# A change to a kernel

A Trainium2 kernel in raw Bass. Each change is traced through the code before it is run; then its result is given, and at the end why.

## The inputs

The reference program's inputs, by name, type and shape:

~~~text
x: float32 [3125, 256]
src: int32 [103125]
dst: int32 [103125]
edge_attr_8: float32 [103125, 8]
edge_weight: float32 [103125]
L0_gnn_Wq: float32 [256, 256]
L0_gnn_Wk: float32 [256, 256]
L0_gnn_Wv: float32 [256, 256]
L0_gnn_Wo: float32 [256, 256]
L0_ffn_router_w1: float32 [256, 128]
L0_ffn_router_b1: float32 [128]
L0_ffn_router_w2: float32 [128, 6]
L0_ffn_router_b2: float32 [6]
L0_ffn_expert_w1: float32 [6, 256, 256]
L0_ffn_expert_b1: float32 [6, 256]
L0_ffn_expert_w2: float32 [6, 256, 256]
L0_ffn_expert_b2: float32 [6, 256]
L0_ffn_expert_w3: float32 [6, 256, 256]
L0_ffn_expert_b3: float32 [6, 256]
L1_gnn_weight: float32 [256, 256]
L1_gnn_attn_l: float32 [4, 64]
L1_gnn_attn_r: float32 [4, 64]
L1_ffn_Wr: float32 [256, 8]
L1_ffn_br: float32 [8]
L1_ffn_W1: float32 [8, 256, 256]
L1_ffn_b1: float32 [8, 256]
L1_ffn_g1: float32 [8, 256]
L1_ffn_be1: float32 [8, 256]
L1_ffn_m1: float32 [8, 256]
L1_ffn_v1: float32 [8, 256]
L1_ffn_W2: float32 [8, 256, 256]
L1_ffn_b2: float32 [8, 256]
L1_ffn_g2: float32 [8, 256]
L1_ffn_be2: float32 [8, 256]
L1_ffn_m2: float32 [8, 256]
L1_ffn_v2: float32 [8, 256]
L1_ffn_Wo: float32 [8, 256, 256]
L1_ffn_bo: float32 [8, 256]
L2_gnn_W: float32 [2, 128, 256]
L2_gnn_b: float32 [2, 128]
L2_gnn_a: float32 [2, 256]
L2_ffn_weight: float32 [256, 256]
L2_ffn_bias: float32 [256]
L3_gnn_W: float32 [256, 256]
L3_gnn_b: float32 [256]
L3_ffn_gamma: float32 [256]
L3_ffn_beta: float32 [256]
L3_ffn_Wr: float32 [256, 8]
L3_ffn_br: float32 [8]
L3_ffn_W1: float32 [8, 256, 512]
L3_ffn_b1: float32 [8, 512]
L3_ffn_W2: float32 [8, 512, 256]
L3_ffn_b2: float32 [8, 256]
~~~

## The kernel

This version passes the check below. Parts that the changes do not touch are left out, as marked.

~~~python
import concourse.bass as bass
from concourse import mybir
from contextlib import ExitStack
fp32 = mybir.dt.float32
i32 = mybir.dt.int32
bf16 = mybir.dt.bfloat16
ALU = mybir.AluOpType
ACT = mybir.ActivationFunctionType
AX = mybir.AxisListType
P = 128
N = 3125
F = 256
E = 103125
TILES = -(-N // P)
# ... lines 15 to 22 left out
    def sb(self, name, shape, dt=fp32):
        return self.ctx.enter_context(self.nc.sbuf_tensor(f"{self.name}_{name}", shape, dt))
    def ps(self, name, shape, dt=fp32):
        return self.ctx.enter_context(self.nc.psum_tensor(f"{self.name}_{name}", shape, dt))
    def sem(self, name):
        self.sems.append(self.nc.alloc_semaphore(f"{self.name}_{name}"))
        return self.sems[-1]
# ... lines 30 to 37 left out
    return bass.IndirectOffsetOnAxis(ap=ap, axis=0)
# ... lines 39 to 46 left out
        ident = s.sb("ident", [P, P])
        w = s.sb("w", [P, 2, row])
        bias = s.sb("bias", [P, row]) if bias_dram is not None else None
# ... lines 50 to 59 left out
        prod = s.sb("prod", [P, F]) if dots else None
# ... lines 61 to 64 left out
            same = s.sb("same", [P, 2, 2, P])
# ... lines 66 to 82 left out
        stored = [s.sem(f"stored{v}") for v in range(2)]
# ... lines 84 to 281 left out
MIX = 4
def moe_phase(nc, name, ident_dram, left, right, x_dram, mixed_dram, out_dram, router, gate, w1, hidden_act, w2, w3, b3,
              beside, inner_norm=None):
    Ex, _, H = w1.shape
    MB = H // P
# ... lines 287 to 290 left out
    with ExitStack() as ctx:
        s = Scope(nc, ctx, name)
        ident = s.sb("ident", [P, P])
# ... lines 294 to 316 left out
        score = s.sb("score", [P, TILES, MIX])
# ... lines 318 to 331 left out
        acc = s.sb("acc", [P, GROUP, F])
        before = s.sb("before", [P, Ex, Ex])
# ... lines 334 to 340 left out
        total = s.sb("total", [P, TILES])
        if gate != "softmax":
            sel = s.sb("sel", [P, TILES, Ex])
            over = s.sb("over", [P, TILES, Ex, Ex])
            same = s.sb("same", [P, TILES, Ex, Ex])
# ... lines 346 to 369 left out
        shifted = s.sem("shifted")
# ... lines 371 to 380 left out
        stored = s.sem("stored")
# ... lines 382 to 408 left out
        with nc.Block() as block:
# ... lines 410 to 448 left out
            def _(act):
# ... lines 450 to 453 left out
                for g in range(GROUPS):
# ... lines 455 to 470 left out
                    if routed:
                        for i, (t0, t1) in enumerate(halves):
                            act.wait_ge(router_hidden, 2 * g + i + 1)
                            act.activation(rh[:, t0 * P:t1 * P], pA[:, i, 0:(t1 - t0) * P], ACT.Relu,
                                           bias=rb1[:, 0:1]).then_inc(router_act, 1)
# ... lines 476 to 710 left out
SLABS = 3
ROW = F + 4
TARGET_ROW, CHOICE, AHEAD, SHARE = F, F + 1, F + 2, F + 3
def sparse_moe_phase(nc, name, ident_dram, before_dram, x_dram, out_dram, sorted_dram, router, gate, w1, act_1, b1,
                     w2, b2, w3, b3, inner_norm=None, slab=None, clear=None):
    Ex, _, H = w1.shape
    MB = H // P
# ... lines 718 to 720 left out
    BLOCKS = TILES + Ex
# ... lines 722 to 727 left out
    with ExitStack() as ctx:
        s = Scope(nc, ctx, name)
        ident = s.sb("ident", [P, P])
# ... lines 731 to 766 left out
        prior = s.sb("prior", [P, Ex, Ex])
# ... lines 768 to 771 left out
        over_all = s.sb("over", [P, GROUP, Ex, Ex])
        same_all = s.sb("same", [P, GROUP, Ex, Ex])
# ... lines 774 to 786 left out
        ends = s.sb("ends", [P, Ex])
# ... lines 788 to 796 left out
        rows_of = s.sb("rows_of", [P, Ex], i32)
        total = s.sb("total", [P, 1], i32)
# ... lines 799 to 807 left out
        numbered_all = s.sb("numbered", [P, GROUP, Ex])
# ... lines 809 to 844 left out
        shifted = s.sem("shifted")
# ... lines 846 to 862 left out
        pool_waited = s.sem("pool_waited")
# ... lines 864 to 871 left out
        weights = [(wa[:, e], w1[e].rearrange("(k p) n -> p k n", p=P)) for e in range(Ex)]
# ... lines 873 to 885 left out
        def blocks_of(eng, run, loaded=None):
            for e in range(Ex):
# ... lines 888 to 890 left out
                first = eng.value_load(first_block[0:1, e:e + 1], min_val=0, max_val=BLOCKS - 1)
# ... lines 892 to 903 left out
        with nc.Block() as block:
            @block.sync
            def _(sp):
# ... lines 907 to 961 left out
                sp.wait_ge(weights_loaded, 16 * len(weights))
# ... lines 963 to 967 left out
            def _(pool):
# ... lines 969 to 978 left out
                pool.sem_inc(xs_turned, 1)
                pool.sem_inc(plain_ready, 1)
                pool.sem_inc(xs_read, 1)
                pool.dma_start(primed[:], ident_dram[0:1, :]).then_inc(ys_stored, 16)
                def wait_apart(sem, value):
                    pool.wait_ge(sem, value)
                    pool.sem_inc(pool_waited, 1)
# ... lines 986 to 1002 left out
                pool.sem_inc(all_added, 1)
            @block.scalar
            def _(act):
                act.wait_ge(pool_set, 1)
                act.wait_ge(const_loaded, 16 * len(consts))
                def exponentials(g):
                    for i in range(exps):
                        act.wait_ge(shifted, exps * g + i + 1)
                        act.activation(ex_all[:, 0:size(g)], z2_all[:, 0:size(g)], ACT.Exp).then_inc(exp_ready, 1)
                for step in range(PARTS + 1):
                    if step < PARTS:
                        n = size(step)
                        for i in range(norms):
                            act.wait_ge(var_ready, norms * step + i + 1)
                            act.activation(std[:, 0:n], mv[:, 0:n, 1], ACT.Sqrt, bias=epsb[:, 0:1]).then_inc(std_ready, 1)
                    if step > 0 and (not slab or step == PARTS - 2):
                        exponentials(step - 1)
                    if step < PARTS:
# ... lines 1021 to 1023 left out
                        act.activation(all_xT[:, :, 0:n * P].rearrange("p k (t n) -> p t k n", n=P),
                                       pX[:, 0:2 * n * P].rearrange("p (t k n) -> p t k n", k=2, n=P),
                                       ACT.Copy).then_inc(xT_ready, 1)
                        if routed:
                            for i, (t0, t1) in enumerate(halves(step)):
                                act.wait_ge(router_hidden, HALVES[step] + i + 1)
                                act.activation(rh[:, t0 * P:t1 * P], pA[i][:, 0:(t1 - t0) * P], ACT.Relu,
                                               bias=rb1[:, 0:1]).then_inc(router_act, 1)
# ... lines 1032 to 1034 left out
                act.wait_ge(weights_loaded, 16 * len(weights))
                act.wait_ge(plan_ready, 1)
                def run(e, b):
                    for j in range(HID):
                        act.wait_ge(hidden_product, b * HID + (j + 1))
                        if j < MB:
                            to, bias = h1[:, j, :], ha[:, e, j:j + 1]
                        else:
                            to, bias = h2[:, j - MB, :], hb[:, e, j - MB:j - MB + 1]
                        act.activation(to, pA[j][:, 0:PAIR], act_1, bias=bias).then_inc(hidden_ready, 1)
                blocks_of(act, run)
            @block.tensor
            def _(pe):
# ... lines 1048 to 1124 left out
                def turn():
# ... lines 1126 to 1153 left out
                pe.wait_ge(weights_loaded, 16 * len(weights))
# ... lines 1155 to 1159 left out
            def _(dve):
                def norm(g):
# ... lines 1162 to 1164 left out
                    for i in range(norms):
# ... lines 1166 to 1178 left out
                        if i == 1:
                            dve.drain()
                            every = [P, n, F]
                            mine = xn[:, of_part(g), 0:F]
# ... lines 1183 to 1188 left out
                def choose(g):
                    mine, n = of_part(g), size(g)
                    wide, pairs = [P, n, Ex], [P, n, Ex, Ex]
                    z, z2, ex, top, both = (v[:, 0:n] for v in (z_all, z2_all, ex_all, top_all, both_all))
                    over, same, numbered = (v[:, 0:n] for v in (over_all, same_all, numbered_all))
# ... lines 1194 to 1199 left out
                    for i in range(exps):
                        dve.tensor_reduce(top, z, AX.X, ALU.max)
                        dve.drain()
                        dve.tensor_tensor(z2, z, over_experts(top), ALU.subtract).then_inc(shifted, 1)
# ... lines 1204 to 1245 left out
                def put(g):
                    mine, n = of_part(g), size(g)
# ... lines 1248 to 1359 left out
                def weigh(e):
                    number_of = side[:, :, TARGET_ROW - F]
                    dve.tensor_scalar(outside[:], number_of, 0.0, beyond[:, 0:1], ALU.is_equal, ALU.mult)
                    dve.tensor_scalar(inside[:], number_of, -1.0, float(NP - 1), ALU.mult, ALU.add)
                    dve.tensor_scalar(is_first[:], side[:, :, CHOICE - F:CHOICE - F + 1], float(e), None, ALU.is_equal)
# ... lines 1365 to 1381 left out
                dve.tensor_scalar(aimed[:], beyond[:, 0:1].to_broadcast([P, 2]), float(NP - 1), None, ALU.add)
                dve.drain()
                dve.wait_ge(weights_loaded, 16 * len(weights))
# ... lines 1385 to 1387 left out
def ffn0(nc, a, x, out, by_expert, clear):
    p = "L0_ffn_"
    sparse_moe_phase(nc, "ffn0", a["ident"], a["before"], x, out, by_expert[0:6 * REGION, :],
                     (a[p + "router_w1"], a[p + "router_b1"], a[p + "router_w2"], a[p + "router_b2"]),
                     "softmax_top2_softmax", a[p + "expert_w1"], ACT.Relu, a[p + "expert_b1"],
                     a[p + "expert_w2"], a[p + "expert_b2"], a[p + "expert_w3"], a[p + "expert_b3"], clear=clear)
def ffn1(nc, a, left, right, x, mixed, out, beside):
    p = "L1_ffn_"
    moe_phase(nc, "ffn1", a["ident"], left, right, x, mixed, out, (a[p + "Wr"], a[p + "br"]), "softmax", a[p + "W1"],
              [(ACT.Relu, *(a[p + n + str(i)] for n in ("b", "g", "be", "m", "v"))) for i in (1, 2)],
              a[p + "W2"], a[p + "Wo"], a[p + "bo"], beside)
def ffn3(nc, a, x, slab, out, by_expert):
    p = "L3_ffn_"
    sparse_moe_phase(nc, "ffn3", a["ident"], a["before"], x, out, by_expert, (a[p + "Wr"], a[p + "br"]),
                     "top2_softmax", a[p + "W1"], ACT.Gelu, a[p + "b1"], None, None, a[p + "W2"], a[p + "b2"],
# ... lines 1403 to 1409 stand in the diff
N_EXTRA, EXTRA_BASE = 0, 1
NODE, START, DEGREE, TARGET = 0, 1, 2, 3
EDGE_ROWS = -(-E // P)
BUCKETS = P
HEADS = 8
HD = F // HEADS
MSG = HEADS * (HD + 1)
STATE = MSG + HEADS
EDGE = 1 + HEADS
BIG = 1e30
SCALE = float(HD) ** 0.5
ALL_BODIES = TILES * MAIN + 2 * SETS + SETS
def find_edges(nc, s, perm, edges_dram, edges):
    slot = s.sb("edge_slot", [P, SLOTS])
# ... lines 1424 to 1427 left out
    def gather(pool):
        pool.iota(slot[:], [[1, SLOTS]], base=0, channel_multiplier=0, allow_small_or_imprecise_dtypes=True)\
            .then_inc(slot_set, 1)
        for k in range(TILES):
            pool.indirect_dma_start(out=edges[:, k].rearrange("p s c -> p (s c)"), out_offset=None, in_=edges_dram,
                                    in_offset=rows_at(perm[:, k, START:START + 1])).then_inc(edges_loaded[k // GROUP], 16)
    def compute(dve, g):
        if g == 0:
            dve.tensor_copy(degree[:], perm[:, 0:TILES, DEGREE])
            dve.wait_ge(slot_set, 1)
            dve.drain()
        mine = slice(g * GROUP, (g + 1) * GROUP)
        dve.tensor_tensor(pen[:], slot[:].rearrange("p (a s) -> p a s", a=1).to_broadcast([P, GROUP, SLOTS]),
                          degree[:, mine].rearrange("p (t a) -> p t a", a=1).to_broadcast([P, GROUP, SLOTS]), ALU.is_ge)
        dve.drain()
# ... lines 1443 to 1448 stand in the diff
        dve.drain()
    return gather, compute
def front_phase(nc, name, a, ends_dram, keys_dram, order_dram, perm, counts, natural, place, main_bodies, edges, kv_dram,
                q_dram):
    with ExitStack() as ctx:
        s = Scope(nc, ctx, name)
        before = s.sb("before", [P, P])
        ones = s.sb("ones", [P, P])
        apart = s.sb("apart", [P, P])
        shift = s.sb("shift", [P, P])
        corner = s.sb("corner", [P, P])
        ends = s.sb("ends", [P, EDGE_ROWS], i32)
        endsf = s.sb("endsf", [P, EDGE_ROWS])
# ... lines 1462 to 1475 left out
        run = s.sb("run", [P, BUCKETS, TILES])
        keys = run[:].bitcast(i32).rearrange("p b k -> p (b k)").rearrange("p (k b) -> p k b", b=P)
        mine = s.sb("mine", [P, BUCKETS])
        total = s.sb("total", [P, BUCKETS])
# ... lines 1480 to 1489 left out
        ident = s.sb("ident", [P, P])
# ... lines 1491 to 1499 left out
        og = [s.sb(f"og{v}", [P, GROUP, 3 * MSG]) for v in range(2)]
        p_order = s.ps("p_order", [P, 512])
        p_next, p_count = p_order[:, 0:P], p_order[:, P:3 * P]
        tp = s.ps("tp", [P, 3 * 512])
# ... lines 1504 to 1528 left out
        stored = [s.sem(f"stored{v}") for v in range(2)]
# ... lines 1530 to 1532 left out
        with nc.Block() as block:
            @block.sync
            def _(sp):
                sp.dma_start(ends[:], across(ends_dram, EDGE_ROWS)).then_inc(ends_loaded, 16)
# ... lines 1537 to 1539 left out
                sp.dma_start(ident[:], a["ident"]).then_inc(const_loaded, 16)
# ... lines 1541 to 1550 left out
            def _(pool):
# ... lines 1552 to 1576 left out
                pool.partition_all_reduce(most[:], degf[:], P, bass.bass_isa.ReduceOp.max).then_inc(most_ready, 1)
# ... lines 1578 to 1580 left out
            def _(act):
                def deviate(g):
                    act.wait_ge(var_ready, g + 1)
                    act.activation(std[:], mv[:, :, 1], ACT.Sqrt, bias=epsb[:, 0:1]).then_inc(std_ready, 1)
                def copy_turned(g):
# ... lines 1586 to 1588 left out
                    act.activation(xT[g % 2][:].rearrange("p t k n -> p (t k n)"), tp[:, 0:2 * GROUP * P],
                                   ACT.Copy).then_inc(xT_ready, 1)
                def take(g, t):
                    at = g * GROUP + t
                    act.wait_ge(product_ready, at + 1)
                    if t == 0 and g >= 2:
                        act.wait_ge(stored[g % 2], 32 * (g // 2))
                    to = og[g % 2][:, t, :].rearrange("p (h d) -> p h d", d=HD + 1)
                    act.activation(to[:, :, 0:HD], po[at % 2][:, 0:3 * F].rearrange("p (h d) -> p h d", d=HD),
                                   ACT.Copy).then_inc(tile_out, 1)
# ... lines 1599 to 1602 left out
                for g in range(GROUPS):
# ... lines 1604 to 1616 left out
                    act.dma_start(rows(kv_dram, g, GROUP * P), og[g % 2][:, :, 0:2 * MSG]).then_inc(stored[g % 2], 16)
                    act.dma_start(rows(q_dram, g, GROUP * P), og[g % 2][:, :, 2 * MSG:3 * MSG]).then_inc(stored[g % 2], 16)
                for v in range(2):
                    act.wait_ge(stored[v], 32 * len(range(v, GROUPS, 2)))
            @block.tensor
            def _(pe):
                def turn(g):
# ... lines 1624 to 1667 left out
            def _(dve):
# ... lines 1669 to 1743 left out
                dve.scalar_tensor_tensor(offset[:], offset[:], -1.0, total[:], ALU.add, ALU.subtract)
# ... lines 1745 to 1747 left out
                for g in range(GROUPS):
# ... lines 1749 to 1754 left out
                    dve.tensor_reduce(rankf[:, tiles_of(g)], of.rearrange("p b k -> p k b"), AX.X, ALU.add)
# ... lines 1756 to 1770 left out
                dve.tensor_scalar(workf[:, 0:TILES], most[:], float(R - 1), float(R), ALU.add, ALU.max)
                dve.drain()
                dve.tensor_scalar(workf[:, TILES:ALL_TILES], workf[:, TILES:ALL_TILES], float(R - 1), None, ALU.add)
# ... lines 1774 to 1776 left out
                dve.tensor_scalar(bodies[:], bodies[:], R.bit_length() - 1, None, ALU.logical_shift_right)
                dve.drain()
                table = counts[:].rearrange("p (k c) -> p k c", c=2)
                dve.tensor_scalar(main_bodies[:], bodies[:, 0:TILES], float(MAIN), None, ALU.min)
                dve.tensor_scalar(table[:, :, N_EXTRA], bodies[0:1, :], float(MAIN), 0.0, ALU.subtract, ALU.max)
# ... lines 1782 to 1784 left out
                dve.tensor_tensor_scan(sumf[0:1, :], onesf[0:1, 0:ALL_TILES], workf[0:1, :], 0.0, ALU.mult, ALU.add)
                dve.drain()
                dve.tensor_tensor(sumf[0:1, :], sumf[0:1, :], workf[0:1, :], ALU.subtract)
                dve.drain()
                dve.tensor_copy(table[:, :, EXTRA_BASE], sumf[0:1, :])
                dve.drain().then_inc(done, 1)
                dve.wait_ge(done, 1)
                scale(4)
                for g in range(GROUPS):
                    mark_unused(dve, g)
def attention_phase(nc, name, a, perm, main_bodies, edges, kv_dram, q_dram, state_dram):
    with ExitStack() as ctx:
        s = Scope(nc, ctx, name)
        q = s.sb("q", [P, TILES, MSG])
# ... lines 1799 to 1808 stand in the diff
        ones = s.sb("ones", [P, TILES])
        ends = s.sb("ends", [P, TILES])
        past = all_got[:].rearrange("p s r f -> p (s r f)")[:, 0:ALL_BODIES * TILES]\
# ... lines 1812 to 1862 stand in the diff
                def wait_apart(sem, value):
# ... lines 1864 to 1925 stand in the diff
                    dve.tensor_scalar(groups[:], groups[:], SETS.bit_length() - 1, None, ALU.logical_shift_right)
                    dve.tensor_reduce(tile[:], past[:], AX.X, ALU.add)
                    dve.drain()
                    dve.tensor_tensor(past[:], past[:], over(main_bodies[:], every, "p (a t) -> p a t", a=1), ALU.mult)
                    dve.drain()
                    dve.tensor_reduce(turn[:], past[:], AX.X, ALU.add)
# ... lines 1932 to 2002 stand in the diff
        record = s.sb("record", [P, 4], i32)
        own = s.sb("own", [P, MSG])
        state = s.sb("state", [P, STATE])
        edgef = s.sb("edgef", [P, 1])
        endf = s.sb("endf", [P, 1])
        edge = s.sb("edge", [P, 1], i32)
        taken = s.sb("taken", [P, 1])
        pen = s.sb("pen", [P, 1])
        one_edge = s.sb("one_edge", [P, EDGE], i32)
        row = s.sb("row", [P, 2 * MSG])
        prod = s.sb("prod", [P, MSG])
        score = s.sb("score", [P, 2, HEADS])
        top = s.sb("top", [P, HEADS])
# ... lines 2016 to 2022 left out
        shifted = s.sem("shifted")
        weight_ready = s.sem("weight_ready")
        tile_done = s.sem("tile_done")
        stored = s.sem("stored")
        pool_waited = s.sem("pool_waited")
        def slots(eng, body):
            total = eng.value_load(counts[0:1, (ALL_TILES - 1) * 2 + EXTRA_BASE:(ALL_TILES - 1) * 2 + EXTRA_BASE + 1],
                                   min_val=0, max_val=E)
            with eng.If(total > 0):
                with eng.Fori(0, TILES) as t:
                    n = eng.value_load(counts[0:1, bass.ds(t * 2 + N_EXTRA, 1)], min_val=0, max_val=E)
                    base = eng.value_load(counts[0:1, bass.ds(t * 2 + EXTRA_BASE, 1)], min_val=0, max_val=E)
                    with eng.If(n > 0):
                        body(t, n, base)
        with nc.Block() as block:
            @block.gpsimd
            def _(pool):
                def tile(t, n, base):
                    pool.wait_ge(record_ready, t + 1)
                    pool.sem_inc(pool_waited, 1)
                    pool.indirect_dma_start(out=own[:], out_offset=None, in_=q_dram,
                                            in_offset=rows_at(record[:, NODE:NODE + 1])).then_inc(own_loaded, 16)
                    pool.dma_start(state[:], state_dram[bass.ds(t * P, P), :]).then_inc(state_loaded, 16)
                    with pool.Fori(0, n * R) as i:
                        at = base * R + i + 1
                        pool.wait_ge(edge_ready, at)
                        pool.sem_inc(pool_waited, 1)
                        pool.indirect_dma_start(out=one_edge[:], out_offset=None, in_=edges_dram,
                                                in_offset=rows_at(edge[:, 0:1])).then_inc(edge_loaded, 16)
                        pool.wait_ge(edge_loaded, at * 16)
                        pool.sem_inc(pool_waited, 1)
# ... lines 2054 to 2056 left out
                    pool.sem_inc(pool_waited, 1)
                    pool.dma_start(state_dram[bass.ds(t * P, P), :], state[:]).then_inc(stored, 16)
                    pool.wait_ge(stored, t * 16 + 16)
                slots(pool, tile)
            @block.scalar
            def _(act):
                def tile(t, n, base):
                    with act.Fori(0, n * R) as i:
                        at = base * R + i + 1
                        act.wait_ge(shifted, at)
                        act.activation(weight[:].rearrange("p a h -> p (a h)"), score[:].rearrange("p a h -> p (a h)"),
                                       ACT.Exp).then_inc(weight_ready, 1)
                slots(act, tile)
            @block.vector
            def _(dve):
                sums = state[:, 0:MSG].rearrange("p (h d) -> p h d", h=HEADS)
                peak = state[:, MSG:STATE]
                def over(ap, n):
                    return ap.rearrange("p (h a) -> p h a", a=1).to_broadcast([P, HEADS, n])
                def tile(t, n, base):
# ... lines 2077 to 2086 left out
                    with dve.Fori(0, n * R) as i:
# ... lines 2088 to 2108 left out
                        dve.drain().then_inc(shifted, 1)
# ... lines 2110 to 2144 left out
DENSE = 22
LATE = TILES - DENSE
# ... lines 2147 to 2150 left out
def find_slots(nc, s, natural, links_dram, slots, cell_at, cell_of):
# ... lines 2152 to 2157 left out
    late = slice(DENSE, TILES)
# ... lines 2159 to 2163 left out
    source = s.sb("source", [P, LATE, SLOTS])
# ... lines 2165 to 2232 left out
def add_cells(s, tables, cell_at, cell_of, rounds):
    added = [[s.sem(f"cells_added{j}_{t}") for t in range(LATE)] for j in range(2)]
    pool_waited = s.sem("cells_waited")
    def run(pool):
        issued = [0, 0]
        for i, j in rounds:
            for t in range(LATE):
                if issued[j] > 0:
                    pool.wait_ge(added[j][t], issued[j] * 16)
                    pool.sem_inc(pool_waited, 1)
# ... lines 2243 to 2246 left out
        for j in range(2):
            for t in range(LATE):
                if issued[j] > 0:
                    pool.wait_ge(added[j][t], issued[j] * 16)
                    pool.sem_inc(pool_waited, 1)
    return run
def table_phase(nc, name, a, slots, count_rows, weight_slabs, xt_dram, left, right_rows, beside):
# ... lines 2254 to 2260 left out
    with ExitStack() as ctx:
        s = Scope(nc, ctx, name)
        ident = s.sb("ident", [P, P])
# ... lines 2264 to 2302 left out
        with nc.Block() as block:
            @block.sync
            def _(sp):
                sp.dma_start(ident[:], a["ident"]).then_inc(const_loaded, 16)
# ... lines 2307 to 2320 left out
            def _(pool):
                pool.iota(iota[:], [[1, P]], base=0, channel_multiplier=0, allow_small_or_imprecise_dtypes=True)
                pool.drain().then_inc(pool_set, 1)
                pool.sem_inc(pairs_summed, AHEAD)
                pool.sem_inc(row_read, 1)
                pool.sem_inc(row_stored, 16)
                pool.sem_inc(slab_stored, 32)
# ... lines 2328 to 2335 left out
            def _(dve):
# ... lines 2337 to 2346 left out
                def pick(i):
                    dve.tensor_copy(picked[:], slots[:, :, bass.ds(i * 2, 2), :]).then_inc(slots_picked, 1)
# ... lines 2349 to 2397 left out
            def _(act):
                def read(i, v):
                    act.wait_ge(slab_stored, i * 16 + 16)
                    for c in range(CHUNKS):
# ... lines 2402 to 2405 left out
                        act.activation(weight_slab[v][:, :, at].rearrange("p n (b r) -> p n b r", b=2),
                                       of[:, BOTH:2 * BOTH], ACT.Copy).then_inc(pairs_read, 1)
# ... lines 2408 to 2413 left out
                act.sem_inc(pairs_read, 2)
                all_pairs(act, read)
def spill_phase(nc, name, perm, counts, src_dram, weight_dram, count_table, weight_table):
    with ExitStack() as ctx:
# ... lines 2418 to 2426 left out
        edge = s.sb("edge", [P, 1], i32)
        source = s.sb("source", [P, 1], i32)
# ... lines 2429 to 2438 left out
        pool_waited = s.sem("pool_waited")
        def rows_at(ap):
            return bass.IndirectOffsetOnAxis(ap=ap, axis=0)
        def slots(eng, body):
            total = eng.value_load(counts[0:1, (ALL_TILES - 1) * 2 + EXTRA_BASE:(ALL_TILES - 1) * 2 + EXTRA_BASE + 1],
                                   min_val=0, max_val=E)
# ... lines 2445 to 2451 left out
        with nc.Block() as block:
            @block.gpsimd
            def _(pool):
                def tile(t, n, base):
                    with pool.Fori(0, n * R) as i:
                        at = base * R + i + 1
                        pool.wait_ge(edge_ready, at)
                        pool.sem_inc(pool_waited, 1)
# ... lines 2460 to 2515 left out
def edge_phase(nc, name, h, number, cells_of, x_dram, out_dram):
    HEADS = 2
    HD = F // HEADS
# ... lines 2519 to 2521 left out
    BLOCKS = -(-TILES // PASSES)
    BANKS = -(-BLOCKS * HEADS // PER)
    passes = [(b, min(b + BLOCKS, TILES)) for b in range(0, TILES, BLOCKS)]
    with ExitStack() as ctx:
# ... lines 2526 to 2533 left out
        fade = s.sb("fade", [P, TILES, HEADS])
        steep = [s.sb(f"steep{v}", [P, BLOCKS * P]) for v in range(HEADS)]
        edge = [s.sb(f"edge{v}", [P, BLOCKS * P]) for v in range(HEADS)]
# ... lines 2537 to 2540 left out
        fade_ready = s.sem("fade_ready")
# ... lines 2542 to 2553 left out
        out_ready = s.sem("out_ready")
        stored = s.sem("stored")
        def rows_of(dram, b0, b1):
            return dram[b0 * P:b1 * P, :].rearrange("(k p) n -> p k n", p=P)
        with nc.Block() as block:
# ... lines 2559 to 2579 left out
            def _(act):
                act.activation(fade[:], h[:, :, F + HEADS:F + 2 * HEADS], ACT.Exp, scale=-0.2).then_inc(fade_ready, 1)
                act.wait_ge(rows_ready, 1)
                for n, (b0, b1) in enumerate(passes):
                    w = (b1 - b0) * P
                    with act.Fori(0, GROUPS) as g:
                        for k in range(GROUP):
# ... lines 2587 to 2589 left out
                            for v in range(HEADS):
                                act.wait_ge(exps_used, (g * GROUP + (n * TILES + k)) * HEADS + (v + 1))
                                act.activation(steep[v][:, 0:w], number[:, v, b0 * P:b1 * P], ACT.Exp, scale=-0.8,
                                               bias=minus[:, bass.ds(g * GROUP + k, 1), v]).then_inc(exps_ready, 1)
# ... lines 2594 to 2686 left out
def build_program(nc, a, out):
    def dram(name, shape, dt=fp32):
        return nc.dram_tensor(name, shape, dt, kind="Internal").ap()
    ident = a["ident"]
    order = dram("order", (NP, 4), i32)
    kv, q = dram("kv", (NP, 2 * MSG)), dram("q", (NP, MSG))
    state = dram("state", ((TILES + 1) * P, STATE))
# ... lines 2694 to 2700 left out
    with nc.sbuf_tensor("perm", [P, ALL_TILES, 4], i32) as perm, \
            nc.sbuf_tensor("counts", [1, ALL_TILES * 2], i32) as counts, \
            nc.sbuf_tensor("main_bodies", [P, TILES], fp32) as main_bodies, \
            nc.sbuf_tensor("place", [P, TILES], i32) as place, \
            nc.sbuf_tensor("natural", [P, TILES, 2], i32) as natural:
        with nc.sbuf_tensor("edges", [P, TILES, SLOTS, EDGE], i32) as edges:
# ... lines 2707 to 2714 left out
        with nc.sbuf_tensor("cell_at", [P, 2, LATE, SLOTS], i32) as cell_at, \
                nc.sbuf_tensor("cell_of", [P, 2, LATE, SLOTS], fp32) as cell_of:
            with nc.sbuf_tensor("zeros", [P, 640], fp32) as zeros:
                ffn0(nc, a, xs[1], xs[2], by_expert, (zeros, late_rows))
            with nc.sbuf_tensor("left", [P, TILES, F + 8], fp32) as left, \
                    nc.sbuf_tensor("right", [P, TILES, F + 8], fp32) as right:
                with nc.sbuf_tensor("slots", [P, 3, SLOT_TILES, SLOTS], fp32) as slots:
# ... lines 2722 to 2729 left out
        with nc.sbuf_tensor("h", [P, TILES, F + 4], fp32) as h, nc.sbuf_tensor("number", [P, 2, NP], fp32) as number:
# ... lines 2731 to 2733 left out
    with nc.sbuf_tensor("x6", [P, TILES, F], fp32) as x6, nc.sbuf_tensor("hw", [P, TILES, F], fp32) as hw, \
            nc.sbuf_tensor("slabs", [P, SLABS, TILES * P], fp32) as slabs:
        projection_phase(nc, "ffn2", ident, xs[5], [a["L2_ffn_weight"]], [], res_dram=xs[5],
                         bias_dram=a["L2_ffn_bias"], rows_to=x6)
        projection_phase(nc, "hw", ident, None, [a["L3_gnn_W"]], [], kept=x6, rows_to=hw,
                         ahead=[(slabs[:, j, :], weight_slabs[j, :, :]) for j in range(SLABS)])
# ... lines 2740 to 2782 left out
~~~

## The check

Each version is built for the chip and then run in the instruction-level simulator with its race detector on. The run must end, and the outputs must be finite and agree with the reference within bounds. A version can fail by a data race, a semaphore race, a deadlock, NaN or inf, wrong values, a read of memory that it has not written, or a refusal by the build. The simulator fills memory that was never written with NaN and refuses most reads of bytes that still belong to an earlier tile.

## Change 1, to the kernel above

~~~diff
--- before.py
+++ after.py
@@ -1403,7 +1403,6 @@
                      inner_norm=(a[p + "gamma"], a[p + "beta"]), slab=slab)
 R = 8
 SETS = 4
-LAG = 2
 SLOTS = 64
 MAIN = SLOTS // R
 ALL_TILES = TILES + 3
@@ -1443,6 +1442,7 @@
         dve.tensor_scalar(pen[:], pen[:], -BIG, None, ALU.mult)
         dve.drain()
         dve.wait_ge(edges_loaded[g], 16 * GROUP)
+        dve.tensor_copy(edges[:].bitcast(fp32)[:, mine, :, 0], edges[:, mine, :, 0])
         bias = edges[:].bitcast(fp32)[:, mine, :, 1:EDGE]
         dve.tensor_tensor(bias, bias, pen[:].rearrange("p t (s a) -> p t s a", a=1).to_broadcast([P, GROUP, SLOTS, HEADS]),
                           ALU.add)
@@ -1799,10 +1799,11 @@
         all_got = s.sb("got", [P, SETS, R, 2 * MSG])
         got = [all_got[:, k] for k in range(SETS)]
         index = [s.sb(f"index{k}", [P, R], i32) for k in range(SETS)]
-        prod = s.sb("prod", [P, R, HEADS, HD])
+        prod = [s.sb(f"prod{v}", [P, R, HEADS, HD + 1]) for v in range(2)]
         score = [s.sb(f"score{v}", [P, R + 1, HEADS]) for v in range(2)]
-        keep = [s.sb(f"keep{k}", [P, HEADS]) for k in range(SETS)]
-        acc = s.sb("acc", [P, TILES + 1, STATE])
+        out = [s.sb(f"out{k}", [P, STATE]) for k in range(SETS)]
+        peak = [out[k][:, MSG:STATE] for k in range(SETS)]
+        faded = [s.sb(f"faded{v}", [P, MSG]) for v in range(2)]
         ident = s.sb("ident", [P, P])
         scaled = s.sb("scaled", [P, P])
         number = s.sb("number", [P, ALL_BODIES])
@@ -1812,51 +1813,63 @@
             .rearrange("p (b t) -> p b t", t=TILES)
         tile = s.sb("tile", [P, ALL_BODIES])
         turn = s.sb("turn", [P, ALL_BODIES])
-        tile_of = s.sb("tile_of", [P, LAG + ALL_BODIES], i32)
+        first = s.sb("first", [P, ALL_BODIES])
         piece_of = s.sb("piece_of", [P, ALL_BODIES], i32)
-        done_at = s.sb("done_at", [P, TILES], i32)
+        tile_of = s.sb("tile_of", [P, ALL_BODIES], i32)
         groups = s.sb("groups", [P, 1], i32)
-        p_msg = [s.ps(f"p_msg{k}", [P, 512]) for k in range(SETS)]
-        p_q = [s.ps(f"p_q{v}", [P, 512]) for v in range(2)]
+        p_out = [s.ps(f"p_out{k}", [P, 512]) for k in range(SETS)]
+        p_stage = [s.ps(f"p_stage{v}", [P, 512]) for v in range(2)]
+        p_q = [p_stage[v][:, 0:MSG] for v in range(2)]
+        p_bias = [p_stage[v][:, MSG:MSG + R * HEADS] for v in range(2)]
+        p_index = [p_stage[v][:, MSG + R * HEADS:MSG + R * EDGE] for v in range(2)]
         p_weight = [s.ps(f"p_weight{v}", [P, 512]) for v in range(2)]
         const_loaded = s.sem("const_loaded")
         scaled_ready = s.sem("scaled_ready")
         number_set = s.sem("number_set")
         plan_ready = s.sem("plan_ready")
+        all_stored = s.sem("all_stored")
         q_loaded = s.sem("q_loaded")
-        index_ready = s.sem("index_ready")
+        pool_waited = s.sem("pool_waited")
+        index_ready = [s.sem(f"index_ready{k}") for k in range(SETS)]
         gathered = [s.sem(f"gathered{k}") for k in range(SETS)]
+        staged = [s.sem(f"staged{k}") for k in range(SETS)]
+        biased = [s.sem(f"biased{k}") for k in range(SETS)]
+        shifted = [s.sem(f"shifted{k}") for k in range(SETS)]
+        weights_ready = [s.sem(f"weights_ready{k}") for k in range(SETS)]
+        msg_ready = [s.sem(f"msg_ready{k}") for k in range(SETS)]
+        fade_ready = [s.sem(f"fade_ready{k}") for k in range(SETS)]
         summed = [s.sem(f"summed{k}") for k in range(SETS)]
-        pool_waited = s.sem("pool_waited")
-        staged = s.sem("staged")
-        shifted = s.sem("shifted")
-        weights_ready = s.sem("weights_ready")
-        keep_ready = s.sem("keep_ready")
-        msg_ready = s.sem("msg_ready")
-        out_ready = s.sem("out_ready")
-        stored = s.sem("stored")
-        bias = edges[:].bitcast(fp32).rearrange("p t s c -> p (t s) c")
-        source = edges[:].rearrange("p t s c -> p (t s) c")
+        out_ready = [s.sem(f"out_ready{k}") for k in range(SETS)]
+        stored = [s.sem(f"stored{k}") for k in range(SETS)]
+        edge = edges[:].bitcast(fp32).rearrange("p t s c -> p (t s) c")
         def group_count(eng):
             return eng.value_load(groups[0:1, 0:1], min_val=1, max_val=TILES * MAIN // SETS)
         def piece(eng, b):
             return eng.value_load(piece_of[0:1, bass.ds(b, 1)], min_val=0, max_val=TILES * MAIN - 1)
+        def rounds(eng):
+            return eng.Fori(1, group_count(eng) + 1)
         with nc.Block() as block:
             @block.sync
             def _(sp):
                 sp.dma_start(ident[:], a["ident"]).then_inc(const_loaded, 16)
                 sp.wait_ge(plan_ready, 1)
-                for t in range(TILES):
-                    finished = sp.value_load(done_at[0:1, t:t + 1], min_val=1, max_val=TILES * MAIN + LAG)
-                    sp.wait_ge(out_ready, finished)
-                    sp.dma_start(state_dram[t * P:(t + 1) * P, :], acc[:, t, :]).then_inc(stored, 16)
-                sp.wait_ge(stored, 16 * TILES)
+                with rounds(sp) as g:
+                    for k in range(SETS):
+                        t = sp.value_load(tile_of[0:1, bass.ds(g * SETS + (k - SETS), 1)], min_val=0, max_val=TILES)
+                        sp.wait_ge(out_ready[k], g + 1)
+                        sp.dma_start(state_dram[bass.ds(t * P, P), :], out[k][:]).then_inc(stored[k], 16)
+                last_round = group_count(sp)
+                for k in range(SETS):
+                    sp.wait_ge(stored[k], last_round * 16 + 16)
+                    sp.sem_inc(all_stored, 1)
             @block.gpsimd
             def _(pool):
                 pool.iota(number[:], [[1, ALL_BODIES]], base=0, channel_multiplier=0, allow_small_or_imprecise_dtypes=True)
                 pool.drain().then_inc(number_set, 1)
                 for k in range(SETS):
+                    pool.sem_inc(stored[k], 16)
                     pool.sem_inc(summed[k], 1)
+                    pool.sem_inc(out_ready[k], 1)
                 for k in range(TILES):
                     pool.indirect_dma_start(out=q[:, k, :], out_offset=None, in_=q_dram,
                                             in_offset=rows_at(perm[:, k, NODE:NODE + 1])).then_inc(q_loaded, 16)
@@ -1864,62 +1877,80 @@
                     pool.wait_ge(sem, value)
                     pool.sem_inc(pool_waited, 1)
                 wait_apart(plan_ready, 1)
-                with pool.Fori(0, group_count(pool)) as g:
+                with rounds(pool) as g:
                     for k in range(SETS):
-                        wait_apart(index_ready, g * SETS + (k + 1))
-                        wait_apart(summed[k], g + 1)
+                        wait_apart(index_ready[k], g)
+                        wait_apart(summed[k], g)
                         for r in range(R):
                             pool.indirect_dma_start(out=got[k][:, r, :], out_offset=None, in_=kv_dram,
                                                     in_offset=rows_at(index[k][:, r:r + 1])).then_inc(gathered[k], 16)
             @block.scalar
             def _(act):
+                def find_index(k):
+                    act.activation(index[k][:], p_index[k % 2], ACT.Copy).then_inc(index_ready[k], 1)
+                def add_bias(k):
+                    act.activation(prod[k % 2][:, :, :, HD], p_bias[k % 2].rearrange("p (r h) -> p r h", h=HEADS), ACT.Copy)\
+                        .then_inc(biased[k], 1)
+                def keep_sums(k):
+                    act.activation(out[k][:, 0:MSG], p_out[k][:, 0:MSG], ACT.Copy).then_inc(out_ready[k], 1)
                 act.wait_ge(plan_ready, 1)
-                with act.Fori(0, group_count(act)) as g:
+                for k in range(SETS):
+                    act.activation(index[k][:], edge[:, bass.ds(piece(act, k) * R, R), 0], ACT.Copy).then_inc(index_ready[k], 1)
+                act.wait_ge(staged[0], 1)
+                add_bias(0)
+                with rounds(act) as g:
                     for k in range(SETS):
-                        b, v = g * SETS + k, k % 2
-                        act.wait_ge(shifted, b + 1)
-                        act.activation(p_weight[v][:, 0:R * HEADS], score[v][:, 0:R, :].rearrange("p r h -> p (r h)"),
-                                       ACT.Exp).then_inc(weights_ready, 1)
-                        act.activation(keep[k][:], score[v][:, R, :], ACT.Exp).then_inc(keep_ready, 1)
+                        b, v, after = g * SETS + (k - SETS), k % 2, (k + 1) % SETS
+                        act.wait_ge(shifted[k], g)
+                        act.activation(p_weight[v][:, 0:(R + 1) * HEADS], score[v][:].rearrange("p r h -> p (r h)"), ACT.Exp)\
+                            .then_inc(weights_ready[k], 1)
+                        act.wait_ge(stored[after], g * 16 if k < SETS - 1 else g * 16 + 16)
+                        act.activation(score[1 - v][:, R, :], peak[k], ACT.Identity, bias=first[:, bass.ds(b + 1, 1)])
+                        act.wait_ge(staged[after], g if k < SETS - 1 else g + 1)
+                        add_bias(after)
+                        find_index(k)
+                        act.wait_ge(summed[k], g + 1)
+                        keep_sums(k)
             @block.tensor
             def _(pe):
-                def stage(b, v):
-                    rows_of = q[:, bass.ds(piece(pe, b) // MAIN, 1), :].rearrange("p a (h d) -> p (a h) d", h=HEADS)
-                    nc.tensor.matmul(p_q[v][:, 0:F], scaled[:], rows_of[:, :, 0:HD], start=True, stop=True).then_inc(staged, 1)
+                def stage(b, k):
+                    at, ahead = piece(pe, b), piece(pe, b + SETS)
+                    nc.tensor.matmul(p_q[k % 2], scaled[:], q[:, bass.ds(at // MAIN, 1), :].rearrange("p a d -> p (a d)"),
+                                     start=True, stop=True)
+                    nc.tensor.matmul(p_bias[k % 2], ident[:], edge[:, bass.ds(at * R, R), 1:EDGE], start=True, stop=True)
+                    nc.tensor.matmul(p_index[k % 2], ident[:], edge[:, bass.ds(ahead * R, R), 0], start=True, stop=True)\
+                        .then_inc(staged[k], 1)
                 pe.wait_ge(const_loaded, 16)
                 pe.wait_ge(scaled_ready, 1)
                 pe.wait_ge(plan_ready, 1)
                 pe.wait_ge(q_loaded, 16 * TILES)
-                for v in range(2):
-                    stage(v, v)
-                with pe.Fori(0, group_count(pe)) as g:
+                for k in range(2):
+                    stage(k, k)
+                with rounds(pe) as g:
                     for k in range(SETS):
-                        b, v = g * SETS + k, k % 2
-                        pe.wait_ge(msg_ready, b + 1)
-                        stage(b + 2, v)
+                        b = g * SETS + (k - SETS)
+                        pe.wait_ge(msg_ready[k], g)
+                        pe.wait_ge(index_ready[k], g + 1)
+                        stage(b + 2, (k + 2) % SETS)
+                        pe.wait_ge(out_ready[k], g)
                         for r in range(R):
-                            last = nc.tensor.matmul(p_msg[k][:, 0:MSG], ident[:], got[k][:, r, MSG:2 * MSG],
-                                                    start=(r == 0), stop=(r == R - 1))
-                        last.then_inc(summed[k], 1)
+                            nc.tensor.matmul(p_out[k][:, 0:MSG], ident[:], got[k][:, r, MSG:2 * MSG], start=(r == 0), stop=False)
+                        pe.wait_ge(fade_ready[k], g)
+                        nc.tensor.matmul(p_out[k][:, 0:MSG], ident[:], faded[k % 2][:], start=False, stop=True).then_inc(summed[k], 1)
             @block.vector
             def _(dve):
                 def over(ap, shape, pattern, **kw):
                     return ap.rearrange(pattern, **kw).to_broadcast(shape)
-                def find_index(b, k):
-                    dve.tensor_copy(index[k][:], source[:, bass.ds(piece(dve, b) * R, R), 0]).then_inc(index_ready, 1)
                 def plan():
                     every = [P, ALL_BODIES, TILES]
                     dve.memset(ones[:], 1.0)
-                    dve.memset(tile_of[:, 0:LAG], TILES)
-                    for k in range(SETS - LAG, SETS):
-                        dve.memset(p_msg[k][:], 0.0)
-                        dve.memset(keep[k][:], 0.0)
+                    dve.memset(score[0][:, R, :], -BIG)
+                    dve.memset(out[SETS - 1][:], 0.0)
                     dve.drain()
                     dve.tensor_tensor_scan(ends[:], ones[:], main_bodies[:], 0.0, ALU.mult, ALU.add)
                     dve.drain()
                     dve.wait_ge(number_set, 1)
                     dve.tensor_scalar(groups[:], ends[:, TILES - 1:TILES], float(SETS - 1), None, ALU.add)
-                    dve.tensor_scalar(done_at[:], ends[:], float(LAG), None, ALU.add)
                     dve.tensor_tensor(past[:], over(number[:], every, "p (b a) -> p b a", a=1),
                                       over(ends[:], every, "p (a t) -> p a t", a=1), ALU.is_ge)
                     dve.drain()
@@ -1932,71 +1963,42 @@
                     dve.drain()
                     dve.tensor_tensor(turn[:], number[:], turn[:], ALU.subtract)
                     dve.drain()
+                    dve.tensor_scalar(first[:], turn[:], 0.0, -BIG, ALU.is_equal, ALU.mult)
+                    dve.tensor_copy(tile_of[:], tile[:])
                     dve.scalar_tensor_tensor(turn[:], tile[:], float(MAIN), turn[:], ALU.mult, ALU.add)
                     dve.drain()
                     dve.tensor_scalar(piece_of[:], turn[:], float(TILES * MAIN - 1), None, ALU.min)
-                    dve.tensor_copy(tile_of[:, LAG:], tile[:])
                     dve.drain().then_inc(plan_ready, 1)
-                def sums_of(t):
-                    return acc[:, bass.ds(t, 1), 0:MSG].rearrange("p a (h d) -> p (a h) d", h=HEADS)
-                def peak_of(t):
-                    return acc[:, bass.ds(t, 1), MSG:STATE].rearrange("p a h -> p (a h)")
-                def tile_at(b):
-                    return dve.value_load(tile_of[0:1, bass.ds(b, 1)], min_val=0, max_val=TILES)
-                def fade(t, k):
-                    dve.tensor_tensor(sums_of(t), sums_of(t),
-                                      over(keep[k % SETS][:], [P, HEADS, HD + 1], "p (h a) -> p h a", a=1), ALU.mult)
-                def add_sums(t, k, times):
-                    dve.wait_ge(summed[k % SETS], times)
-                    dve.tensor_tensor(sums_of(t), sums_of(t),
-                                      p_msg[k % SETS][:, 0:MSG].rearrange("p (h d) -> p h d", h=HEADS), ALU.add)\
-                        .then_inc(out_ready, 1)
                 plan()
-                for k in range(SETS):
-                    find_index(k, k)
                 dve.wait_ge(const_loaded, 16)
                 dve.tensor_scalar(scaled[:], ident[:], SCALE, None, ALU.mult).then_inc(scaled_ready, 1)
-                dve.memset(acc[:, :, 0:MSG], 0.0)
-                dve.memset(acc[:, :, MSG:STATE], -BIG)
-                dve.drain()
-                with dve.Fori(0, group_count(dve)) as g:
+                with rounds(dve) as g:
                     for k in range(SETS):
-                        b, v = g * SETS + k, k % 2
+                        v = k % 2
                         keys = got[k][:, :, 0:MSG].rearrange("p r (h d) -> p r h d", h=HEADS)[:, :, :, 0:HD]
                         values = got[k][:, :, MSG:2 * MSG].rearrange("p r (h d) -> p r h d", h=HEADS)
-                        dve.wait_ge(gathered[k], g * (16 * R) + 16 * R)
-                        dve.wait_ge(staged, b + 1)
-                        dve.tensor_tensor(prod[:], keys, over(p_q[v][:, 0:F], [P, R, HEADS, HD], "p (a h d) -> p a h d", a=1, h=HEADS),
-                                          ALU.mult)
-                        t, late = tile_at(b + LAG), tile_at(b)
-                        at = piece(dve, b)
-                        dve.tensor_copy(score[v][:, R, :], peak_of(t))
-                        find_index(b + SETS, k)
+                        mine = over(p_q[v], [P, R, HEADS, HD + 1], "p (a h d) -> p a h d", a=1, h=HEADS)
+                        weights = p_weight[v][:, 0:R * HEADS]
+                        keep = p_weight[v][:, R * HEADS:(R + 1) * HEADS]
+                        dve.wait_ge(gathered[k], g * (16 * R))
+                        dve.wait_ge(biased[k], g)
+                        dve.tensor_tensor(prod[v][:, :, :, 0:HD], keys, mine[:, :, :, 0:HD], ALU.mult)
                         dve.drain()
                         dve.tensor_reduce(score[v][:, 0:R, :].rearrange("p r h -> p (r h)"),
-                                          prod[:].rearrange("p r h d -> p (r h) d"), AX.X, ALU.add)
-                        dve.drain()
-                        dve.tensor_tensor(score[v][:, 0:R, :], score[v][:, 0:R, :], bias[:, bass.ds(at * R, R), 1:EDGE], ALU.add)
-                        dve.drain()
-                        dve.tensor_reduce(peak_of(t), score[v][:].rearrange("p r h -> p h r"), AX.X, ALU.max)
-                        dve.drain()
-                        dve.tensor_tensor(score[v][:], score[v][:], over(peak_of(t), [P, R + 1, HEADS], "p (a h) -> p a h", a=1),
-                                          ALU.subtract).then_inc(shifted, 1)
-                        fade(late, k - LAG)
-                        dve.drain()
-                        dve.wait_ge(weights_ready, b + 1)
-                        dve.tensor_tensor(values, values,
-                                          over(p_weight[v][:, 0:R * HEADS], [P, R, HEADS, HD + 1], "p (r h a) -> p r h a",
-                                               h=HEADS, a=1), ALU.mult).then_inc(msg_ready, 1)
-                        add_sums(late, k - LAG, g + (2 if k >= LAG else 1))
-                total = group_count(dve) * SETS
-                for end in range(LAG):
-                    late = tile_at(total + end)
-                    dve.drain()
-                    dve.wait_ge(keep_ready, total)
-                    fade(late, end - LAG)
-                    dve.drain()
-                    add_sums(late, end - LAG, group_count(dve) + 1)
+                                          prod[v][:].rearrange("p r h d -> p (r h) d"), AX.X, ALU.add)
+                        dve.drain()
+                        dve.tensor_reduce(peak[k], score[v][:].rearrange("p r h -> p h r"), AX.X, ALU.max)
+                        dve.drain()
+                        dve.tensor_tensor(score[v][:], score[v][:], over(peak[k], [P, R + 1, HEADS], "p (a h) -> p a h", a=1),
+                                          ALU.subtract).then_inc(shifted[k], 1)
+                        dve.wait_ge(weights_ready[k], g)
+                        dve.tensor_tensor(values, values, over(weights, [P, R, HEADS, HD + 1], "p (r h a) -> p r h a", h=HEADS, a=1),
+                                          ALU.mult).then_inc(msg_ready[k], 1)
+                        dve.wait_ge(out_ready[k - 1], g if k == 0 else g + 1)
+                        dve.tensor_tensor(faded[v][:].rearrange("p (h d) -> p h d", h=HEADS),
+                                          out[k - 1][:, 0:MSG].rearrange("p (h d) -> p h d", h=HEADS),
+                                          over(keep, [P, HEADS, HD + 1], "p (h a) -> p h a", a=1), ALU.mult)\
+                            .then_inc(fade_ready[k], 1)
 def overflow_phase(nc, name, perm, counts, edges_dram, kv_dram, q_dram, state_dram):
     with ExitStack() as ctx:
         s = Scope(nc, ctx, name)
~~~

### Trace

1. The diff, in order.
 - `LAG` is removed.
 - `find_edges` gains an in-place int-to-fp32 copy of `edges` column 0.
 - Buffers: `prod` becomes two `[P, R, HEADS, HD + 1]`; `keep` and `acc` give way to four `out`, with `peak` views and two `faded`; `first` is new; `tile_of` loses its offset; `done_at` goes.
 - PSUM: four `p_out`, two `p_stage` cut into `p_q`, `p_bias` and `p_index`, and two `p_weight`.
 - Semaphores become per set.
 - SP stores one `out[k]` per body. Pool gathers by `rounds`. ACT takes over index, bias, carried peak and sums. PE stages three products and adds `faded`. DVE keeps product, reduce, peak, shift, weighting and fade. `plan` adds `first`.

2. Constants and banks. HD = 32, MSG = 8*33 = 264, STATE = 272, EDGE = 9. In `p_stage`, `p_q` is columns 0..263, `p_bias` 264..327 and `p_index` 328..335. Widths 264, 64 and 8 match their moving operands. Banks: 4 + 2 + 2 = 8, all of PSUM. In SBUF `acc` (26*272*4 = 28,288 bytes) leaves, while four `out` (4,352), one more `prod` and two `faded` enter, so space shrinks.

3. Does the in-place conversion damage anything? `edges_loaded[g]` is waited on first. Source and destination are the same 4-byte words, and the following add touches only columns 1..8. A drain follows. Row numbers stay near 3200, exact in fp32. Lines 2707 to 2714 are left out, so another int reader there cannot be excluded; the overflow code gathers from `edges_dram`.

4. Index bounds. ALL_BODIES = 200 + 8 + 4 = 212. With 50 rounds the last b is 199. `stage(b + 2)` reads piece 201 and, ahead, 205; `first` is read at 200. All are inside. `rounds` runs g = 1..G, so b = 4g + k - 4 starts at 0. `tile_of` uses the same index and names tile 0 first.

5. Three matmuls with `start=True` share a bank. Does clearing hurt? Each is a one-matmul group on its own columns, and the Trainium skill on PSUM says `first_mm` clears bits, not data. Nothing accumulates there. In `p_out[k]`, r = 0 starts, r = 1..7 add, and `faded` adds last, with no other group in that bank. Closed.

6. Staging counts. The prelude gives `staged[0]` = `staged[1]` = 1. In round g, k = 0 and 1 bring `staged[2]` and `staged[3]` to g; k = 2 and 3 bring `staged[0]` and `staged[1]` to g + 1. ACT asks `staged[after] >= g` for k = 0..2 and g + 1 for k = 3. They match. PE reuses `p_stage[v]` only after `msg_ready[k] >= g` and `index_ready[k] >= g + 1`; the first follows the DVE read of `p_q`, the second the ACT read of `p_index` and the earlier one of `p_bias`. While DVE reads bank 1-v for b+1, ACT's `find_index(k)` reads bank v. No collision.

7. Gather reuse. `index_ready[k]` is 1 before the rounds and g + 1 after `find_index` in round g. That write follows `shifted[k] >= g`, which follows `gathered[k] >= 128g`, so the old index list has been consumed. Pool refills `got[k]` after `summed[k] >= g`; the first unit comes from Pool itself. A PE increment cannot precede it, since it needs the gathers.

8. Is the carried peak ordered? DVE writes `peak[k]`, drains and raises `shifted[k]`. ACT reads it, writes `score[1 - v][:, R, :]`, then `add_bias(after)` raises `biased`. ScalarE is strict FIFO in the Trainium skill's account, and DVE waits `biased` before using that row. Body 0 has the drained `score[0]` memset. `peak[k]` is rewritten in round g+1 only behind `stored[k] >= 16g + 16`, reached through ACT's wait before `add_bias`.

9. Accumulation. At b = 0 DVE needs `out_ready[3] >= 1`, Pool's unit, and multiplies zeroed `out[3]` by keep = exp(-1e30 - peak) = 0. Afterwards `out_ready[k - 1] >= g + 1`, or g for k = 0, names body b-1. `faded[v]` was last read by PE for b-2, before the b-1 sum. PE enters `p_out[k]` after `out_ready[k] >= g`. At a new tile `first` adds -1e30, so keep is 0 for a node with a live edge; rows without edges keep finite values.

10. Can the engines block each other? ACT(b) needs `staged` of b+1, made in PE(b-1). PE(b) needs DVE(b)'s weights and ACT(b)'s index; the index, and the Exp behind the weights, are issued before ACT waits `summed`. DVE(b)'s fade needs ACT(b-1). SP needs only `out_ready`. There is no cycle, from the first round to the last.

11. SP stores. Each body executes `sp.dma_start(state_dram[bass.ds(t * P, P), :], out[k][:]).then_inc(stored[k], 16)`. The old code stored each tile once, from `acc[:, t, :]`. A tile now has one to eight bodies. With E = 33 N the mean degree is 33, so about five bodies of R = 8 are normal. For a tile with bodies 0, 1, 2, the destinations of `out[0]`, `out[1]`, `out[2]` are the same DRAM rows.

12. Does anything order store b+1 after store b? SP waits only `out_ready[k] >= g + 1`. ACT raises it for b+1 after the `stored[after]` wait in body b+1, which names set (k+2) % 4. In round 1, body 1 waits `stored[2] >= 16`, met by Pool's initial 16. No store is involved. In a middle round, body b+1 waits for the store of b-2. So b-1, b and b+1 may all be in flight. The final waits on `stored[k]` come after everything and leave these pairs unordered.

13. Does the common SP queue order them? The Trainium skill's DMA page says two DMAs through the same engine and queue are not ordered, that a later one may finish before an earlier write, and that the completion semaphore is the available ordering. The compute between bodies lengthens the gap but makes no dependency. This is a write-write overlap on `state_dram`, where the last partial result must win.

14. Forecast. On-chip handoffs, counts and banks close. The fault met first is the unordered repeated store of one tile's rows, which should show as a DRAM data race as soon as body 1 stores tile 0. The remaining doubt is whether the check treats same-queue DMA writes as ordered; in that case the version would pass.

Verdict before the run: it fails with a data race (chance of passing: 42 in 100).

### Result

The version failed with a data race.

~~~text
RaceCondition: Single-core race (core 0)
WRITE(state) without proper synchronization with prior op WRITE(state) that updates gnn0_stored0 to 32, but this WRITE only waited on gnn0_stored0 >= 0. Both are SDMA packets (numbered per (queue, engine) ring, over the whole run, in the order their producers registered them): prior is packets on HWDGE queue of SP (qSPDynamicHW) engines 0,1,2,3,4,5,6,7,8,9,10,11,12,13,14,15 (#13 on engine 0); current is packets on HWDGE queue of SP (qSPDynamicHW) engines 0,1,2,3,4,5,6,7,8,9,10,11,12,13,14,15 (#14 on engine 0): same ring (engine 0), but no packet from #13 up to (not including) #14 carries DMB o [cut]
Prior Instruction I-1050 :  SP DMACopy out=[dt.float32@state_set:R[SP_tmp_1048][[272, 128], [1, 272]], R64[SP_bcreg1_lo:SP_bcreg1_hi]] in=[dt.float32@gnn0_out0_set:[[272, 128], [1, 272]], R64[SP_bcreg1_lo:SP_bcreg1_hi]] queue=qSPDynamicHW mode=Copy oob_is_err=True cce_op=AluOpType.bypass single_packet=False ant_dge_precooked=True  update:S[gnn0_stored0]+=16
Current Instruction I-1073 :  SP DMACopy out=[dt.float32@state_set:R[SP_tmp_1071][[272, 128], [1, 272]], R64[SP_bcreg1_lo:SP_bcreg1_hi]] in=[dt.float32@gnn0_out1_set:[[272, 128], [1, 272]], R64[SP_bcreg1_lo:SP_bcreg1_hi]] queue=qSPDynamicHW mode=Copy oob_is_err=True cce_op=AluOpType.bypass single_packet=False ant_dge_precooked=True  update:S[gnn0_stored1]+=16
~~~

## Trying a fix

Steps 11 to 13 found this fault: I-1050 stores out0 and brings gnn0_stored0 from 16 to 32; I-1073 stores out1 over the same state rows, having waited on gnn0_stored0 >= 0. SP must await each preceding store's full count, including set 3's across rounds.

~~~diff
--- before.py
+++ after.py
@@ -1858,4 +1858,5 @@
                         t = sp.value_load(tile_of[0:1, bass.ds(g * SETS + (k - SETS), 1)], min_val=0, max_val=TILES)
                         sp.wait_ge(out_ready[k], g + 1)
+                        sp.wait_ge(stored[k - 1], g * 16 if k == 0 else g * 16 + 16)
                         sp.dma_start(state_dram[bass.ds(t * P, P), :], out[k][:]).then_inc(stored[k], 16)
                 last_round = group_count(sp)
~~~

Stores now form a chain. With Pool's initial 16, stored[k] is 16g + 16 after round g, so k = 1 to 3 ask that count of the preceding set, and k = 0 asks 16g of stored[3], met by Pool's unit in round 1. SP waits only for stores already issued, so no cycle arises, and its next increment follows the wait. No memory is added. The risk left is a hidden fault in later handoffs or in unprinted readers of edges column 0. Chance of passing: 82 in 100.

The patched version passed the check.

The run confirms that waiting for each preceding store removes the reported race, and it brought out no further fault; the patched version was not run on a chip. The patch cures the fault. It gives up the overlap of neighbouring stores, including the last store of one tile and the first of the next, whose rows differ and need no order. The printed lines show no other place to mend.

## Why change 1 failed

The deciding rule is in the Trainium skill's DMA page and in the message alike: a shared ring does not order two writes. A completion wait does, or, by the message, a barrier packet. Before the change, SP stored each tile once, from its own `acc[:, t, :]` to its own rows, so no two of these stores overlapped.

By that page a chip could also be harmed, since an older partial sum could land last.

The trace in hindsight. The forecast was right, and for the true cause. Steps 11 to 13 decided it, and they hold. Step 3 left open whether other lines read `edges` column 0 as integers; the patched version passed, which settles that doubt for this check. The doubt of step 14, whether the checker counts same-queue writes as ordered, is settled by "no packet from #13 up to (not including) #14 carries DMB".

To carry over. When one final store per DRAM block becomes a store per partial result, check that each store is ordered after the completion of the previous store to the same rows, by a wait of its own or through a chain of waits; the same issuing queue and a wait on the source data do not supply that.
